# A change to a kernel

A Trainium2 kernel in raw Bass. Each change is traced through the code before it is run; then its result is given, and at the end why.

## The inputs

From the reference program:

~~~python
kernel_name = 'mk_early_fusion_embed_d1_tok_img256_r4_84b7fb'
~~~

The reference program's inputs, by name, type and shape:

~~~text
x: float32 [64, 3, 96, 96]
x_txt: int32 [64, 77]
L0_tok_W: float32 [64, 768]
L0_tok_b: float32 [64]
L0_txt_emb: float32 [64, 128]
L0_txt_W_upd: float32 [128, 128]
L0_txt_b_upd: float32 [128]
L0_txt_W_f: float32 [128, 128]
L0_txt_b_f: float32 [128]
L0_txt_decay_param: float32 [1]
L0_txt_norm_g: float32 [128]
L0_txt_norm_b: float32 [128]
L0_txt_cms_ln_g: float32 [4, 128]
L0_txt_cms_ln_b: float32 [4, 128]
L0_txt_cms_W1: float32 [4, 128, 512]
L0_txt_cms_b1: float32 [4, 512]
L0_txt_cms_W2: float32 [4, 512, 128]
L0_txt_cms_b2: float32 [4, 128]
L0_txt_head_W: float32 [128, 64]
L0_txt_head_b: float32 [64]
L0_attn_fw_W_in: float32 [64, 256]
L0_attn_fw_conv_w: float32 [128, 4]
L0_attn_fw_conv_b: float32 [128]
L0_attn_fw_W_x: float32 [128, 48]
L0_attn_fw_W_dt: float32 [16, 128]
L0_attn_fw_b_dt: float32 [128]
L0_attn_fw_A_log: float32 [128, 16]
L0_attn_fw_D: float32 [128]
L0_attn_fw_W_out: float32 [128, 64]
L0_attn_bw_W_in: float32 [64, 256]
L0_attn_bw_conv_w: float32 [128, 4]
L0_attn_bw_conv_b: float32 [128]
L0_attn_bw_W_x: float32 [128, 48]
L0_attn_bw_W_dt: float32 [16, 128]
L0_attn_bw_b_dt: float32 [128]
L0_attn_bw_A_log: float32 [128, 16]
L0_attn_bw_D: float32 [128]
L0_attn_bw_W_out: float32 [128, 64]
L0_attn_merge_W: float32 [128, 64]
L0_ffn_Wq_pk: float32 [64, 512]
L0_ffn_pk_keys: float32 [2, 64, 8, 32]
L0_ffn_Wq: float32 [64, 512]
L0_ffn_keys_table: float32 [32768, 64]
L0_ffn_values_table: float32 [32768, 64]
L0_ffn_Wo: float32 [512, 64]
~~~

## The kernel

This version passes the check below. Parts that the changes do not touch are left out, as marked.

~~~python
from contextlib import ExitStack
import numpy as np
import concourse.bass as bass
from concourse import mybir
ALU = mybir.AluOpType
ACT = mybir.ActivationFunctionType
AX = mybir.AxisListType
F32 = mybir.dt.float32
BF16 = mybir.dt.bfloat16
I32 = mybir.dt.int32
U32 = mybir.dt.uint32
B = 64
NI, NT = 36, 77
T = NI + NT
KC = 6
E = 64
DM = 128
VOCAB = 64
LAYERS = 4
FC = 4
NS = 16
# ... lines 22 to 27 stand in the diff
TOP = 16
KV = 2 * E
CA, CB = 4 * TOP, 12 * 4
# ... lines 31 to 33 left out
PAIRS = H * TOP
BANK_TOKENS = 512 // H
DENSE = 2
RH = H - DENSE
GP = RH * TOP
LEND = H // DENSE
NB = NK * NK // 128
# ... lines 41 to 48 stand in the diff
SPLIT = 6
LOG_EXP = "natural_log_exp_and_others"
LOG_MAX = 87.0
COLS = ['b_upd', 'b_f', 'norm_g', 'norm_b', 'decay', 'eps', 'iota']
WIDE = [('ident', DM), ('mean128', DM), ('w_upd', DM), ('w_f', DM),
        ('w1', LAYERS * FC * DM), ('w2', LAYERS * FC * DM), ('head_w', E), ('tok_w', KC * E),
        ('ln_g', LAYERS), ('ln_b', LAYERS), ('b1', LAYERS * FC), ('b2', LAYERS),
# ... lines 56 to 61 left out
    at, out = 0, {}
# ... lines 63 to 66 left out
WIDE_AT, WIDE_N = offsets(WIDE)
SLIM_AT, SLIM_N = offsets(SLIM)
class Signal:
    def __init__(self, sem, steps):
        self.sem, self.steps, self.next = sem, steps, 0
    def at(self, b, step):
        return self.sem, b * len(self.steps) + self.steps.index(step) + 1
    def of(self, step):
        assert self.steps[self.next] == step, (self.steps[self.next], step)
        self.next = (self.next + 1) % len(self.steps)
        return self.sem, 1
# ... lines 78 to 96 stand in the diff
        def bank(name):
            return ctx.enter_context(nc.psum_tensor(name, [128, 512], F32))
        def signal(name, steps):
            return Signal(ctx.enter_context(nc.semaphore(name)), steps)
        def sem(name):
            return ctx.enter_context(nc.semaphore(name))
        wide = sb("wide", [128, WIDE_N])
        slim = sb("slim", [64, SLIM_N])
        def W(name):
            a, n = WIDE_AT[name]
            return wide[:, a:a + n]
# ... lines 108 to 110 left out
        def col(name, i=0):
            a, _ = WIDE_AT[name]
            return wide[:, a + i:a + i + 1]
        def scol(name):
            a, _ = SLIM_AT[name]
            return slim[:, a:a + 1]
        ident = W('ident')
        w1 = W('w1').rearrange("p (l c f) -> p l c f", l=LAYERS, c=FC)
        w2 = W('w2').rearrange("p (l c f) -> p l c f", l=LAYERS, c=FC)
        tok_w = W('tok_w').rearrange("p (c e) -> p c e", c=KC)
# ... lines 121 to 129 left out
        xin = sb("xin", [128, 2, KC, NI])
# ... lines 131 to 135 left out
        xe = sb("xe", [128, NT])
        mem_in = sb("mem_in", [128, NT])
        mems = sb("mems", [128, NT])
        xt = sb("xt", [128, NT])
        cen = sb("cen", [128, NT])
        sq = sb("sq", [128, NT])
        lnv = sb("lnv", [128, NT])
        rstd = sb("rstd", [128, NT])
        hn = sb("hn", [128, NT])
        hid = sb("hid", [128, FC, NT])
        decay_e = sb("decay_e", [128, 3])
        hT = sb("hT", [64, T])
# ... lines 148 to 188 left out
        bf_state = state_all[:, :].bitcast(BF16)
        hit = [bf_state[0:T, HITS_AT + q * PAIRS * TOP:HITS_AT + (q + 1) * PAIRS * TOP].rearrange("t (c r) -> t c r", r=TOP)
               for q in range(2)]
        same_key = [bf_state[0:T, d * 2 * NK * TOP:(d + 1) * 2 * NK * TOP].rearrange("t (q k r) -> t q k r", q=2, r=TOP)
                    for d in range(DENSE)]
        rows = sb("rows", [PAIRS, 2, T], I32)
        wsum = sb("wsum", [T, H])
        wrec = sb("wrec", [T, H])
        spread = sb("spread", [PAIRS, 2, T, H])
        qT = sb("qT", [64, 2, H, T])
        top_less = sb("top_less", [T, 2, DENSE])
# ... lines 200 to 222 stand in the diff
        decay_bank = [mix_bank, wide_bank]
        def decay_of(g):
            return decay_bank[g % 2][:, 0:NG * T].rearrange("p (n t) -> p n t", n=NG)
        def decay_cols(g):
            return decay_of(g)[:, :, 0:1]
        flat = mix_bank[0:T, 0:PAIRS]
        found = mix_bank[0:T, PAIRS:PAIRS + DENSE * TOP].rearrange("t (d s) -> t d s", d=DENSE)
        dense_sum = head_bank[1][:, 392:392 + T]
# ... lines 231 to 237 left out
        less_max = sb("less_max", [T, H])
        rrec = sb("rrec", [T, H])
        causal_bf = sb("causal_bf", [128, T], BF16)
# ... lines 241 to 247 stand in the diff
        x_in = [sem(f"x_in{p}") for p in range(2)]
        tok_in = [sem(f"tok_in{p}") for p in range(2)]
        gathered = [sem(f"gathered{c}") for c in range(len(CHUNKS))]
        out_sent = [sem(f"out_sent{p}") for p in range(2)]
        setup_v = sem("setup_v")
        setup_a = sem("setup_a")
        text_v = signal("text_v", ["tokens", "onehot", "mask", "keep", "mem_in", "mems", "x", "center", "scaled", "x_n"]
                        + each("center", "scaled", "h", "x"))
        text_a = signal("text_a", ["embed", "square", "log", "rstd"] + each("square", "log", "rstd", "gelu"))
        text_p = signal("text_p", ["embed", "u", "f", "mean", "var"] + each("mean", "var", "hidden", "out")
# ... lines 258 to 266 left out
        mix_a = signal("mix_a", ["stream", "square", "log", "rstd", "pad", "z", "gate_e", "gate_l", "gate", "dt_pre", "bc",
# ... lines 268 to 270 left out
        mix_p = signal("mix_p", ["mean", "var", "xz", "dt_pre", "bc"]
                       + ["b_f0", "b_f1", "b_f2", "b_f3", "b_b0", "b_b1", "b_b2", "b_b3"]
                       + ["c_f0", "c_f1", "c_f2", "c_f3", "c_b0", "c_b1", "c_b2", "c_b3"]
                       + ["y", "merged", "mean2", "var2", "sims0", "sims1", "heads"])
        key_p = signal("key_p", ["found", "flat", "lend", "rows_turn", "wts_turn"])
# ... lines 276 to 285 stand in the diff
                                 "wsum", "wrec", "wts", "rows"])
        sum_p = signal("sum_p", [f"c{c}" for c in range(len(CHUNKS))])
        sum_a = signal("sum_a", ["low", "high"])
        att_p = signal("att_p", ["sim", "vw", "turn", "out"])
        att_v = signal("att_v", ["max", "less_max", "sum", "rec"])
        att_a = signal("att_a", ["exp", "vw", "probs", "turn", "out"])
# ... lines 292 to 321 left out
        def first(b, n=1):
            return isinstance(b, int) and b < n
        @block.sync
        def _(sp):
            sp.dma_start(wide[:, :], wide_d).then_inc(weights_in, 16)
            sp.dma_start(slim[:, :], slim_d).then_inc(weights_in, 16)
            token_rows = tokens.rearrange("(b o) t -> b o t", o=1)
            def load(b, p):
                sp.dma_start(xin[:, p, :, :], x[b]).then_inc(x_in[p], 16)
# ... lines 331 to 345 stand in the diff
            g.tensor_copy(ident_bf[:, :], ident).then_inc(setup_g, 1)
            g.wait_ge(setup_g, 1)
            g.tensor_copy(causal_bf[:, :], W('causal'))
            g.tensor_scalar(times_nk[:, :], ident, float(NK), None, ALU.mult).then_inc(setup_g, 1)
# ... lines 350 to 354 left out
            g.tensor_copy(pick_key[0:NK, :, :].rearrange("p m (i j) -> p (m i) j", i=2),
                          ident[0:NK, 0:NK].unsqueeze(2).to_broadcast([NK, NK, NK])).then_inc(setup_g, 1)
            g.wait_ge(setup_g, 4)
            g.tensor_copy(pick_key[NK:128, :, :].rearrange("p m (i j) -> p (m i) j", i=2),
                          ident[NK:128, NK:128].unsqueeze(1).to_broadcast([NK, NK, NK])).then_inc(setup_g, 1)
            g.wait_ge(setup_g, 5)
# ... lines 361 to 375 stand in the diff
            gather(1, 1)
            with g.Fori(1, B // 2) as i:
                gather(i * 2, 0)
                gather(i * 2 + 1, 1)
        @block.vector
        def _(v):
            v.memset(xpad[:, :, 0:TAPS - 1], 0.0)
            v.wait_ge(weights_in, 32)
            v.tensor_scalar(a_neg[:, :], W('a_log'), LOG_MAX, None, ALU.min).then_inc(setup_v, 1)
# ... lines 385 to 394 left out
            def text(b, p, k):
                v.wait_ge(tok_in[p], (k + 1) * 16)
                v.tensor_copy(tok_f[:, :], tok_i[:, p, :]).then_inc(*text_v.of("tokens"))
                v.wait_ge(*text_v.at(b, "tokens"))
                if not first(b):
                    v.wait_ge(*text_p.at(b - 1, "embed"))
                v.tensor_scalar(onehot[:, :], tok_f[0:64, :], col('iota')[0:64], None,
                                ALU.is_equal).then_inc(*text_v.of("onehot"))
                v.tensor_scalar(mask[:, :], tok_f[:, :], 0.0, None, ALU.not_equal).then_inc(*text_v.of("mask"))
                v.wait_ge(*text_v.at(b, "mask"))
# ... lines 405 to 418 stand in the diff
                v.tensor_tensor(cen[:, :], xt[:, :], text_bank[:, 0:NT], ALU.subtract).then_inc(*text_v.of("center"))
                yield
                v.wait_ge(*text_a.at(b, "rstd"))
                v.tensor_tensor(hn[:, :], cen[:, :], rstd[:, :], ALU.mult).then_inc(*text_v.of("scaled"))
                v.wait_ge(*text_v.at(b, "scaled"))
                v.tensor_scalar(xt[:, :], hn[:, :], col('norm_g'), col('norm_b'), ALU.mult,
                                ALU.add).then_inc(*text_v.of("x_n"))
                yield
                for i in range(LAYERS):
                    v.wait_ge(*text_p.at(b, f"mean{i}"))
                    v.tensor_tensor(cen[:, :], xt[:, :], text_bank[:, 0:NT],
                                    ALU.subtract).then_inc(*text_v.of(f"center{i}"))
                    yield
                    v.wait_ge(*text_a.at(b, f"rstd{i}"))
                    v.tensor_tensor(sq[:, :], cen[:, :], rstd[:, :], ALU.mult).then_inc(*text_v.of(f"scaled{i}"))
                    v.wait_ge(*text_v.at(b, f"scaled{i}"))
                    v.tensor_scalar(hn[:, :], sq[:, :], col('ln_g', i), col('ln_b', i), ALU.mult,
# ... lines 436 to 442 stand in the diff
                yield
                v.wait_ge(*mix_p.at(b, "mean"))
                v.tensor_tensor(mcen[:, :], hT[:, :], mix_bank[0:64, 0:T], ALU.subtract).then_inc(*mix_v.of("center"))
                yield
                v.wait_ge(*mix_a.at(b, "rstd"))
# ... lines 448 to 450 left out
                v.wait_ge(*mix_a.at(b, "pad"))
# ... lines 452 to 464 left out
                v.wait_ge(*mix_a.at(b, "gate"))
                v.tensor_tensor(act[:, :, :], pre[:, :, :], gate[:, :, :], ALU.mult).then_inc(*mix_v.of("silu"))
                yield
                v.wait_ge(*mix_a.at(b, "bc"))
                v.tensor_copy(bc_parts[:, :, :], xbc[:, :, :]).then_inc(*mix_v.of("bc_hi"))
                for lo, rest, part in ((64, "bc_rest", "bc_mid"), (96, "bc_last", "bc_lo")):
                    v.wait_ge(*mix_v.at(b, "bc_hi" if lo == 64 else "bc_mid"))
# ... lines 472 to 474 left out
                    v.tensor_copy(bc_parts[lo:128, :, :], xbc[lo:128, :, :]).then_inc(*mix_v.of(part))
                v.wait_ge(*mix_a.at(b, "dt_log"))
# ... lines 477 to 485 left out
                def scan(r, g):
                    d = "fb"[r]
                    v.wait_ge(*mix_a.at(b, f"decay_{d}{g}"))
# ... lines 489 to 535 left out
                v.tensor_tensor(h2T[:, p, :], hT[:, :], mix_bank[0:64, 256:256 + T], ALU.add).then_inc(*mix_v.of("h2"))
# ... lines 537 to 541 left out
                v.wait_ge(*mix_a.at(b, "rstd2"))
# ... lines 543 to 545 left out
            def keys(b, p, k):
                groups = [(q, h) for q in range(2) for h in range(H)]
                for q in range(2):
# ... lines 549 to 551 left out
                    if q == 1:
                        ins.then_inc(*den_v.of("own_sims"))
# ... lines 554 to 559 left out
                v.tensor_scalar(top_less[:, :, :], topv[:, :, RH:H, 0], -1.0, None,
                                ALU.mult).then_inc(*den_v.of("top_less"))
# ... lines 562 to 648 left out
                v.tensor_copy(topf[:, 0, RH:H, :], found).then_inc(*key_v.of("found"))
                v.tensor_tensor(vals[:, 0, 0:GP], flat[:, 0:GP], W('head_base')[0:T], ALU.add).then_inc(*key_v.of("rows_f"))
# ... lines 651 to 660 left out
                if not first(b, 2):
                    v.wait_ge(gathered[len(CHUNKS) - 1], (b - 1) * 16 * CHUNKS[-1])
                v.tensor_copy(rows[:, p, :], mix_bank[:, 0:T]).then_inc(*key_v.of("rows"))
                yield
            def dense(b, p, k):
                v.wait_ge(*den_a.at(b, "s"))
                part = [s_parts[:, c, :, :, :].rearrange("t d q k -> t q d k") for c in range(3)]
                v.tensor_copy(part[0], own_sims[:, :, :, :]).then_inc(*den_v.of("hi"))
                v.wait_ge(*den_v.at(b, "hi"))
                v.tensor_tensor(own_sims[:, :, :, :], own_sims[:, :, :, :], part[0], ALU.subtract).then_inc(*den_v.of("rest"))
                v.wait_ge(*den_v.at(b, "rest"))
                v.tensor_copy(part[1], own_sims[:, :, :, :]).then_inc(*den_v.of("mid"))
                v.wait_ge(*den_v.at(b, "mid"))
                v.tensor_tensor(own_sims[:, :, :, :], own_sims[:, :, :, :], part[1], ALU.subtract).then_inc(*den_v.of("last"))
                v.wait_ge(*den_v.at(b, "last"))
                v.tensor_copy(part[2], own_sims[:, :, :, :]).then_inc(*den_v.of("lo"))
                yield
                v.wait_ge(*key_v.at(b, "found"))
                for d in range(DENSE):
                    v.tensor_tensor(same_key[d], topf[:, :, RH + d, :].unsqueeze(2).to_broadcast([T, 2, NK, TOP]),
# ... lines 681 to 697 stand in the diff
                return idle(2 * (len(CHUNKS) - SPLIT))
            def attend(b, p, k):
                yield
                v.wait_ge(*att_p.at(b, "sim"))
                for c in range(2):
                    ins = v.tensor_reduce(rmax[:, 4 * c:4 * c + 4], head_bank[c][0:T, 0:4 * T].rearrange("t (h j) -> t h j", h=4),
# ... lines 704 to 709 left out
                v.tensor_reduce(rsum[:, :], att[:, :, :], AX.X, ALU.add).then_inc(*att_v.of("sum"))
                v.wait_ge(*att_v.at(b, "sum"))
# ... lines 712 to 716 left out
        def _(a):
# ... lines 718 to 723 left out
            def stats(sig, b, cen_ap, sq_ap, lnv_ap, rstd_ap, bank_ap, centre, var_at, names):
                square, log, rstd_name = names
                parts = cen_ap.shape[0]
                a.wait_ge(*centre)
                a.activation(sq_ap, cen_ap, ACT.Square).then_inc(*sig.of(square))
                a.wait_ge(*var_at)
                a.activation(lnv_ap, bank_ap, ACT.Ln, bias=col('eps')[0:parts]).then_inc(*sig.of(log))
# ... lines 731 to 737 stand in the diff
                      mix_v.at(b, f"center{i}"), mix_p.at(b, f"var{i}"), (f"square{i}", f"log{i}", f"rstd{i}"))
            def keep_turned():
                a.wait_ge(fold_p, 1)
                a.activation(wq_turned, mix_bank[:, 0:4 * E].rearrange("p (c e) -> p c e", c=4), ACT.Copy)
                a.activation(out_turned, wide_bank[0:E, 0:2 * DM].rearrange("p (r n) -> p r n", r=2), ACT.Copy)
                a.activation(x_turned, wide_bank[0:RK, 2 * DM:4 * DM].rearrange("p (r n) -> p r n", r=2),
                             ACT.Copy).then_inc(fold_a, 1)
            def keep_folded():
# ... lines 746 to 750 left out
                a.activation(w_xdt[:, :, :], mix_bank[:, DM:3 * DM].rearrange("p (r n) -> p r n", r=2),
                             ACT.Copy).then_inc(fold_a, 1)
            def text(b, p, k):
                if first(b):
                    keep_turned()
                a.wait_ge(*text_p.at(b, "embed"))
                a.activation(xe[:, :], text_bank[:, 0:NT], ACT.Copy).then_inc(*text_a.of("embed"))
# ... lines 758 to 762 left out
                yield
                for i in range(LAYERS):
                    text_stats(b, i)
# ... lines 766 to 772 stand in the diff
                    if first(b) and i == LAYERS - 1:
                        keep_folded()
                    yield
# ... lines 776 to 783 stand in the diff
                yield
                a.wait_ge(*mix_p.at(b, "xz"))
                xz = wide_bank[:, 0:4 * T].rearrange("p (c t) -> p c t", c=4)
                a.activation(xpad[:, :, TAPS - 1:], xz[:, 0:2, :], ACT.Copy).then_inc(*mix_a.of("pad"))
                a.activation(pre[:, 2:4, :], xz[:, 2:4, :], ACT.Copy).then_inc(*mix_a.of("z"))
                yield
                a.wait_ge(*mix_a.at(b, "z"))
                a.wait_ge(*mix_v.at(b, "conv3"))
                a.activation(gate[:, :, :], pre[:, :, :], ACT.Exp, scale=-1.0).then_inc(*mix_a.of("gate_e"))
                a.wait_ge(*mix_a.at(b, "gate_e"))
                a.activation(gate[:, :, :], gate[:, :, :], ACT.Ln, bias=1.0).then_inc(*mix_a.of("gate_l"))
                a.wait_ge(*mix_a.at(b, "gate_l"))
                a.activation(gate[:, :, :], gate[:, :, :], ACT.Exp, scale=-1.0).then_inc(*mix_a.of("gate"))
                yield
                a.wait_ge(*mix_p.at(b, "dt_pre"))
                for r in range(2):
                    ins = a.activation(dtp[:, r, :], mix_bank[:, 256 + r * T:256 + (r + 1) * T], ACT.Identity,
                                       bias=col('b_dt', r))
                ins.then_inc(*mix_a.of("dt_pre"))
                a.wait_ge(*mix_p.at(b, "bc"))
                a.activation(xbc[:, :, :], wide_bank[:, 0:2 * T].rearrange("p (r t) -> p r t", r=2),
                             ACT.Copy).then_inc(*mix_a.of("bc"))
                a.wait_ge(*mix_a.at(b, "dt_pre"))
                a.activation(dtl[:, :, :], dtp[:, :, :], ACT.Abs).then_inc(*mix_a.of("abs"))
                a.wait_ge(*mix_a.at(b, "abs"))
                a.activation(dtl[:, :, :], dtl[:, :, :], ACT.Exp, scale=-1.0).then_inc(*mix_a.of("exp"))
                a.wait_ge(*mix_a.at(b, "exp"))
                a.activation(dtl[:, :, :], dtl[:, :, :], ACT.Ln, bias=1.0).then_inc(*mix_a.of("dt_log"))
                yield
                for q in range(2 * NS // NG):
# ... lines 814 to 821 left out
                    ins.then_inc(*mix_a.of(f"decay_{'fb'[r]}{g}"))
# ... lines 823 to 838 left out
                ins.then_inc(*mix_a.of("heads"))
                yield
            def keys(b, p, k):
# ... lines 842 to 848 left out
                a.activation(vals[:, :, GP:PAIRS], wide_bank[0:T, 0:2 * DENSE * TOP].rearrange("t (v s) -> t v s", v=2),
                             ACT.Copy).then_inc(*key_a.of("lend"))
                yield
                a.wait_ge(*key_p.at(b, "wts_turn"))
                if not first(b, 2):
                    a.wait_ge(*sum_p.at(b - 2, f"c{len(CHUNKS) - 1}"))
# ... lines 855 to 858 left out
            def dense(b, p, k):
                a.wait_ge(*key_v.at(b, "wrec"))
                a.activation(log_sum[:, :], wsum[:, RH:H], ACT.Ln).then_inc(*den_a.of("log"))
                a.wait_ge(*den_a.at(b, "log"))
                for d in range(DENSE):
                    ins = a.activation(less_sum[:, d:d + 1], log_sum[:, d:d + 1], ACT.Identity, scale=-1.0,
                                       bias=top_less[:, 1, d:d + 1])
                ins.then_inc(*den_a.of("less"))
                a.wait_ge(*den_a.at(b, "less"))
                for d in range(DENSE):
                    a.activation(own_sims[:, 0, d, :], own_sims[:, 0, d, :], ACT.Identity, bias=top_less[:, 0, d:d + 1])
                    ins = a.activation(own_sims[:, 1, d, :], own_sims[:, 1, d, :], ACT.Identity, bias=less_sum[:, d:d + 1])
                ins.then_inc(*den_a.of("s"))
                yield
# ... lines 873 to 902 stand in the diff
                        t0, t1 = half * BANK_TOKENS, min(T, (half + 1) * BANK_TOKENS)
                        a.wait_ge(*sum_p.at(b, f"c{c}"))
                        if half == 0 and not first(b):
                            a.wait_ge(*att_p.at(b - 1, "vw"))
                        n = (t1 - t0) // LEND
                        own = kvT[:, 0:RH, t0:t0 + n * LEND].rearrange("p h (k c) -> p h k c", c=LEND)
# ... lines 909 to 925 left out
            def attend(b, p, k):
                yield
                a.wait_ge(*att_v.at(b, "less_max"))
                for h in range(H):
                    ins = a.activation(att[:, h, :], head_bank[h // 4][0:T, (h % 4) * T:(h % 4 + 1) * T], ACT.Exp,
                                       bias=less_max[:, h:h + 1])
                ins.then_inc(*att_a.of("exp"))
                a.wait_ge(*att_p.at(b, "vw"))
                a.activation(vw[:, :, :], head_bank[0][0:T, :].rearrange("t (h e) -> t h e", h=H),
                             ACT.Copy).then_inc(*att_a.of("vw"))
# ... lines 936 to 949 left out
                a.activation(res[:, p, :], head_bank[0][0:T, 0:E], ACT.Copy).then_inc(*att_a.of("out"))
# ... lines 951 to 954 left out
            for p in range(2):
                a.wait_ge(out_sent[p], 16 * B // 2)
        @block.tensor
        def _(t):
            t.wait_ge(weights_in, 32)
            def mm(o, lhsT, rhs, start=True, stop=True):
                return t.matmul(o, lhsT, rhs, start=start, stop=stop)
# ... lines 962 to 969 left out
            def fold_weights(i):
# ... lines 971 to 976 left out
                if i == 2:
                    for r in range(2):
                        mm(mix_bank[:, r * E:(r + 1) * E], out_turned[:, r, :], merge[:, r, :])
                    for r in range(2):
                        ins = mm(mix_bank[:, (1 + r) * DM:(2 + r) * DM], x_turned[:, r, :], w_dt[:, r, :])
                    ins.then_inc(fold_p, 1)
            def text(b, p, k):
# ... lines 984 to 995 stand in the diff
                    mm(text_bank[:, 0:NT], W('mean128'), xt[:, :]).then_inc(*text_p.of(f"mean{i}"))
# ... lines 997 to 1003 stand in the diff
                yield
                mean(0, "x_n")
                yield
                for i in range(LAYERS):
# ... lines 1008 to 1033 stand in the diff
                    t.wait_ge(*ready)
                    t.nop(nofuse=True)
                    mm(mix_bank[0:64, 0:T], S('mean64'), x_ap).then_inc(*mix_p.of(f"mean{i}"))
                def var(i):
                    t.wait_ge(*mix_v.at(b, f"center{i}"))
                    t.wait_ge(*mix_a.at(b, f"square{i}"))
                    t.nop(nofuse=True)
                    mm(mix_bank[0:64, 128:128 + T], S('mean64'), msq[:, :]).then_inc(*mix_p.of(f"var{i}"))
# ... lines 1042 to 1072 left out
                def row_group(c):
# ... lines 1074 to 1076 left out
                    for n in range(NG):
                        w = m * NS + g * NG + n
                        ins = mm(row_bank[g % 2][:, n * T:(n + 1) * T],
# ... lines 1080 to 1086 stand in the diff
                for c in range(2, 6):
                    row_group(c)
                yield
# ... lines 1090 to 1128 left out
            def keys(b, p, k):
                for _ in range(11):
                    yield
                t.wait_ge(*mix_a.at(b, "heads"))
# ... lines 1133 to 1161 left out
                yield
            def dense(b, p, k):
                yield
# ... lines 1165 to 1181 stand in the diff
                    yield
# ... lines 1183 to 1216 stand in the diff
                    t.nop(nofuse=True)
                    for g in range(STARTS[c], STARTS[c] + CHUNKS[c]):
                        if g == STARTS[c] + CHUNKS[c] // 2:
                            yield
# ... lines 1221 to 1227 stand in the diff
            def sums_low(b, p, k):
                return add_rows(b, p, range(SPLIT))
            def sums_high(b, p, k):
                return add_rows(b, p, range(SPLIT, len(CHUNKS)))
            def attend(b, p, k):
# ... lines 1233 to 1257 left out
                mm(head_bank[0][0:T, 0:E], h2T[:, p, :], ident[0:64, 0:64], False, True).then_inc(*att_p.of("out"))
                yield
            schedule(t, TURN_P, text, mix, keys, dense, sums_low, sums_high, attend)
def kernel(**inputs):
# ... lines 1262 to 1310 left out
    slim = {
# ... lines 1312 to 1315 left out
        'tok_b': a['L0_tok_b'][:, None], 'head_b': txt('head_b')[:, None],
    }
    patches = a['x'].reshape(B, 3, 6, 16, 6, 16).transpose(0, 1, 3, 5, 2, 4).reshape(B, KC, 128, NI)
    arrays = {
        'patches': patches.transpose(0, 2, 1, 3), 'tokens': a['x_txt'],
        'wide_w': np.concatenate([wide[n] for n, _ in WIDE], axis=1),
# ... lines 1322 to 1327 stand in the diff
            for name, v in arrays.items()]
    out = nc.dram_tensor("fused", (B, T, E), F32, kind="ExternalOutput").ap()
    fused_embed_kernel(nc, *args, out)
    r = run_bass_kernel_spmd(nc, [arrays], core_ids=[0])
    return r.results[0]["fused"]
~~~

## The check

Each version is built for the chip and then run in the instruction-level simulator with its race detector on. The run must end, and the outputs must be finite and agree with the reference within bounds. A version can fail by a data race, a semaphore race, a deadlock, NaN or inf, wrong values, a read of memory that it has not written, or a refusal by the build. The simulator fills memory that was never written with NaN and refuses most reads of bytes that still belong to an earlier tile.

## Change 1, to the kernel above

~~~diff
--- before.py
+++ after.py
@@ -22,6 +22,7 @@
 RK = 16
 TAPS = 4
 HITS_AT = 2048
+STREAM = (1 + FC) * NT
 NG = 4
 H = 8
 NK = 64
@@ -41,8 +42,7 @@
 UNIT = 2
 UNITS = NB // UNIT
 TILES = [t for t in range(T) if t % LEND != LEND - 1]
-CHUNKS = [10, 10, 10, 9, 9] + [10, 9, 9, 9]
-SLOTS = 6
+CHUNKS = [12] * 4 + [10, 9, 9, 9]
 STARTS = [sum(CHUNKS[:c]) for c in range(len(CHUNKS))]
 HALF = STARTS.index(TILES.index(BANK_TOKENS))
 BUSY_TOKENS = 16
@@ -78,19 +78,17 @@
 class LoopTurn:
     def __init__(self, value, parity):
         self.value, self.parity = value, parity
-TURN_V = """M T D T D M D D D D D D D D D D D D D D D D D D D T M H H M H T M H T H H A A A A T M M T M M M T M M T M M T M T L L T K K L K K K T K L L K K L T K L L K L K T L K L T K L T K K"""
+TURN_V = """M T D D D D D D D T M D D D D D T D D D D D T M D D D H H M D D D T M H H D T A A D D A A D T M M D D T M M D M D T D D M M D T M M D D T M D D D L L T K K L K K K T K L L K K L T K L L K L K T L K L T K L T K K"""
 TURN_A = TURN_V
 TURN_P = TURN_V
 def idle(steps):
     for _ in range(steps):
         yield
-def slot(p, c):
-    return (p * len(CHUNKS) + c) % SLOTS * max(CHUNKS)
 def per_head(*names):
     return [f"{n}{d}" for d in range(DENSE) for n in names]
 def each(*names):
     return [f"{n}{i}" for i in range(LAYERS) for n in names]
-def fused_embed_kernel(nc, x, tokens, wide_d, slim_d, table, out):
+def fused_embed_kernel(nc, x, tokens, wide_d, slim_d, table, dense_d, out):
     with ExitStack() as ctx:
         def sb(name, shape, dt=F32):
             return ctx.enter_context(nc.sbuf_tensor(name, shape, dt))
@@ -200,23 +198,22 @@
         log_sum = sb("log_sum", [T, DENSE])
         less_sum = sb("less_sum", [T, DENSE])
         own_sims = sb("own_sims", [T, 2, DENSE, NK])
-        parts_at, counts_at = 4096 + 3 * DENSE * 2 * NK, 4096 + 3 * DENSE * (2 * NK + T)
-        s_parts = bf_state[0:T, 4096:parts_at].rearrange("t (c d q k) -> t c d q k", c=3, d=DENSE, q=2)
-        partsT = bf_state[:, parts_at:counts_at].rearrange("p (d c t) -> p d c t", d=DENSE, c=3)
-        countsT = bf_state[:, counts_at:counts_at + DENSE * T].rearrange("p (d t) -> p d t", d=DENSE)
+        s_parts = bf_state[0:T, 4096:4096 + 6 * DENSE * NK].rearrange("t (c d q k) -> t c d q k", c=3, d=DENSE, q=2)
+        partsT = sb("partsT", [128, DENSE, 3, T], BF16)
+        countsT = sb("countsT", [128, DENSE, T], BF16)
         ident_bf = sb("ident_bf", [128, 128], BF16)
         times_nk = sb("times_nk", [128, 128], BF16)
         times_rank = sb("times_rank", [128, TOP, T], BF16)
         pick_key = sb("pick_key", [128, NB, 128], BF16)
         dense_w = sb("dense_w", [128, DENSE * NB, T])
-        dense_tab = sb("dense_tab", [128, DENSE * NB, KV])
-        G = sb("G", [PAIRS, SLOTS * max(CHUNKS), KV])
+        dense_tab = sb("dense_tab", [128, NB, KV])
+        G = sb("G", [PAIRS, len(TILES), KV])
         kvT = sb("kvT", [KV, H, T])
         vw = key_work[:, :, :].rearrange("t a b -> t (a b)").rearrange("t (h e) -> t h e", h=H)
         attT = left[:, :, :].rearrange("t g k -> t (g k)")[:, 0:H * T].rearrange("t (h j) -> t h j", h=H)
         rsum = sb("rsum", [T, H])
         res = sb("res", [T, 2, E])
-        text_bank, hidden_bank = bank("text_bank"), bank("hidden_bank")
+        text_bank, dense_bank = bank("text_bank"), bank("dense_bank")
         mix_bank, wide_bank = bank("mix_bank"), bank("wide_bank")
         row_bank = [bank(f"row_bank{i}") for i in range(2)]
         head_bank = [bank(f"head_bank{i}") for i in range(2)]
@@ -241,7 +238,7 @@
         fa = row_bank[0][0:T, 0:2 * PAIRS].rearrange("t (q c) -> t q c", q=2)
         topf = row_bank[1][0:T, 0:2 * PAIRS].rearrange("t (q h s) -> t q h s", q=2, h=H)
         weights_in = sem("weights_in")
-        dense_in = sem("dense_in")
+        tab_in = [sem(f"tab_in{h}") for h in range(2)]
         setup_g = sem("setup_g")
         fold_p = sem("fold_p")
         fold_a = sem("fold_a")
@@ -276,10 +273,11 @@
         key_a = signal("key_a", ["wexp", "lend", "spread"])
         den_v = signal("den_v", ["own_sims", "top_less", "hi", "rest", "mid", "last", "lo"] + per_head("same_key")
                        + [f"w{d}_{u}" for d in range(DENSE) for u in range(UNITS)])
-        den_a = signal("den_a", ["log", "less", "s"] + per_head("turned")
+        den_a = signal("den_a", ["log", "less", "s"] + per_head("parts", "turned")
                        + [f"e{d}_{u}" for d in range(DENSE) for u in range(UNITS)] + per_head("kept"))
-        den_p = signal("den_p", per_head("turned")
-                       + [f"unit{d}_{u}" for d in range(DENSE) for u in range(UNITS)] + per_head("sum"))
+        den_p = signal("den_p", per_head("parts", "turned")
+                       + [f"unit{d}_{u}" for d in range(DENSE) for u in range(UNITS)]
+                       + [f"sum{q}" for q in range(2 * DENSE)])
         key_v = signal("key_v", ["top8", "left", "top16", "index", "index_f", "cand_a", "cand_b", "best8", "cleft",
                                  "best16", "wraw", "pos", "bits", "bits_f", "ranks_a", "ranks_b", "hit0", "pick0",
                                  "hit1", "pick1", "found", "rows_f",
@@ -331,15 +329,29 @@
                 sp.dma_start(tok_i[:, p, :], token_rows[b].to_broadcast([128, NT])).then_inc(tok_in[p], 16)
             load(0, 0)
             load(1, 1)
-            for d in range(DENSE):
-                own_rows = table[(RH + d) * NK * NK:(RH + d + 1) * NK * NK, :].rearrange("(j m i) d -> i j m d", i=2, m=NB)
-                for i in range(2):
-                    sp.dma_start(dense_tab[i * NK:(i + 1) * NK, d * NB:(d + 1) * NB, :], own_rows[i]).then_inc(dense_in, 16)
-            with sp.Fori(0, B // 2 - 1) as i:
+            def quarter(q):
+                h = q % 2
+                sp.dma_start(dense_tab[:, h * NB // 2:(h + 1) * NB // 2, :],
+                             dense_d[q].rearrange("p (m e) -> p m e", m=NB // 2)).then_inc(tab_in[h], 16)
+            def tables(b, more=True):
+                for q in range(2 * DENSE):
+                    if q < 2 * DENSE - 2 or more:
+                        sp.wait_ge(*den_p.at(b, f"sum{q}"))
+                        quarter((q + 2) % (2 * DENSE))
+            def patches(b, p):
+                sp.wait_ge(*text_v.at(b, "tokens"))
+                sp.wait_ge(*text_p.at(b, "stream"))
+                load(b + 2, p)
+            for q in range(2):
+                quarter(q)
+            for p in range(2):
+                patches(p, p)
+            with sp.Fori(0, B // 2 - 2) as i:
                 for p in range(2):
-                    sp.wait_ge(*text_v.at(i * 2 + p, "tokens"))
-                    sp.wait_ge(*text_p.at(i * 2 + p, "stream"))
-                    load(i * 2 + 2 + p, p)
+                    tables(i * 2 + p)
+                    patches(i * 2 + 2 + p, p)
+            for b in range(B - 4, B):
+                tables(b, b < B - 1)
         @block.gpsimd
         def _(g):
             g.wait_ge(weights_in, 32)
@@ -361,15 +373,13 @@
             def gather(b, p):
                 g.wait_ge(*key_v.at(b, "rows"))
                 for c, n in enumerate(CHUNKS):
-                    if c >= SLOTS:
-                        g.wait_ge(*sum_p.at(b, f"c{c - SLOTS}"))
-                    elif not first(b):
-                        g.wait_ge(*sum_p.at(b - 1, f"c{c + len(CHUNKS) - SLOTS}"))
+                    if not first(b):
+                        g.wait_ge(*sum_p.at(b - 1, f"c{c}"))
                     g.nop(nofuse=True)
-                    for j in range(n):
-                        t = TILES[STARTS[c] + j]
+                    for j in range(STARTS[c], STARTS[c] + n):
+                        t = TILES[j]
                         g.indirect_dma_start(
-                            out=G[:, slot(p, c) + j, :], out_offset=None, in_=table,
+                            out=G[:, j, :], out_offset=None, in_=table,
                             in_offset=bass.IndirectOffsetOnAxis(ap=rows[:, p, t:t + 1], axis=0)
                         ).then_inc(gathered[c], 16)
             gather(0, 0)
@@ -405,14 +415,14 @@
                 v.tensor_scalar(keep[:, :], mask[:, :], decay_less, 1.0, ALU.mult, ALU.add).then_inc(*text_v.of("keep"))
                 yield
                 v.wait_ge(*text_p.at(b, "u"))
-                v.scalar_tensor_tensor(out=mem_in[:, :], in0=text_bank[:, 128:128 + NT], scalar=col('b_upd'),
+                v.scalar_tensor_tensor(out=mem_in[:, :], in0=text_bank[:, 0:NT], scalar=col('b_upd'),
                                        in1=mask[:, :], op0=ALU.add, op1=ALU.mult).then_inc(*text_v.of("mem_in"))
                 v.wait_ge(*text_v.at(b, "mem_in"))
                 v.tensor_tensor_scan(mems[:, :], keep[:, :], mem_in[:, :], 0.0, ALU.mult,
                                      ALU.add).then_inc(*text_v.of("mems"))
                 yield
                 v.wait_ge(*text_p.at(b, "f"))
-                v.scalar_tensor_tensor(out=xt[:, :], in0=text_bank[:, 256:256 + NT], scalar=col('b_f'), in1=xe[:, :],
+                v.scalar_tensor_tensor(out=xt[:, :], in0=text_bank[:, 0:NT], scalar=col('b_f'), in1=xe[:, :],
                                        op0=ALU.add, op1=ALU.add).then_inc(*text_v.of("x"))
                 yield
                 v.wait_ge(*text_p.at(b, "mean"))
@@ -436,7 +446,7 @@
                                     ALU.add).then_inc(*text_v.of(f"h{i}"))
                     yield
                     v.wait_ge(*text_p.at(b, f"out{i}"))
-                    v.scalar_tensor_tensor(out=xt[:, :], in0=text_bank[:, 256:256 + NT], scalar=col('b2', i),
+                    v.scalar_tensor_tensor(out=xt[:, :], in0=text_bank[:, 0:NT], scalar=col('b2', i),
                                            in1=xt[:, :], op0=ALU.add, op1=ALU.add).then_inc(*text_v.of(f"x{i}"))
                     yield
             def mix(b, p, k):
@@ -681,17 +691,16 @@
                                     W('iota64')[0:T].unsqueeze(1).unsqueeze(3).to_broadcast([T, 2, NK, TOP]),
                                     ALU.is_equal).then_inc(*den_v.of(f"same_key{d}"))
                     yield
-                for d in range(DENSE):
+                for d in range(2 * DENSE):
                     yield
                 for d in range(DENSE):
                     for u in range(UNITS):
-                        z = row_bank[u % 2][:, 0:UNIT * T].rearrange("p (n t) -> p n t", n=UNIT)
+                        z = dense_bank[:, 0:UNIT * T].rearrange("p (n t) -> p n t", n=UNIT)
                         part = dense_w[:, d * NB + UNIT * u:d * NB + UNIT * (u + 1), :]
                         v.wait_ge(*den_a.at(b, f"e{d}_{u}"))
                         v.scalar_tensor_tensor(out=part, in0=z, scalar=float(TOP), in1=part, op0=ALU.is_gt,
                                                op1=ALU.mult).then_inc(*den_v.of(f"w{d}_{u}"))
-                        if u % 2 == 1:
-                            yield
+                        yield
             def sums_low(b, p, k):
                 return idle(2 * SPLIT)
             def sums_high(b, p, k):
@@ -731,7 +740,7 @@
                 a.wait_ge(*sig.at(b, log))
                 a.activation(rstd_ap, lnv_ap, ACT.Exp, scale=-0.5).then_inc(*sig.of(rstd_name))
             def text_stats(b, i):
-                stats(text_a, b, cen[:, :], sq[:, :], lnv[:, :], rstd[:, :], text_bank[:, 128:128 + NT],
+                stats(text_a, b, cen[:, :], sq[:, :], lnv[:, :], rstd[:, :], text_bank[:, 0:NT],
                       text_v.at(b, f"center{i}"), text_p.at(b, f"var{i}"), (f"square{i}", f"log{i}", f"rstd{i}"))
             def mix_stats(b, i):
                 stats(mix_a, b, mcen[:, :], msq[:, :], mlnv[:, :], mrstd[:, :], mix_bank[0:64, 128:128 + T],
@@ -766,7 +775,7 @@
                     yield
                     a.wait_ge(*text_p.at(b, f"hidden{i}"))
                     for c in range(FC):
-                        ins = a.activation(hid[:, c, :], hidden_bank[:, c * NT:(c + 1) * NT], ACT.Gelu,
+                        ins = a.activation(hid[:, c, :], text_bank[:, (1 + c) * NT:(2 + c) * NT], ACT.Gelu,
                                            bias=col('b1', i * FC + c))
                     ins.then_inc(*text_a.of(f"gelu{i}"))
                     a.preload_act_table_set(LOG_EXP)
@@ -776,8 +785,8 @@
                     yield
             def mix(b, p, k):
                 a.wait_ge(*text_p.at(b, "stream"))
-                a.activation(hT[:, 0:NI], hidden_bank[0:64, 384:384 + NI], ACT.Identity, bias=scol('tok_b'))
-                a.activation(hT[:, NI:T], hidden_bank[0:64, 384 + NI:384 + T], ACT.Identity,
+                a.activation(hT[:, 0:NI], text_bank[0:64, STREAM:STREAM + NI], ACT.Identity, bias=scol('tok_b'))
+                a.activation(hT[:, NI:T], text_bank[0:64, STREAM + NI:STREAM + T], ACT.Identity,
                              bias=scol('head_b')).then_inc(*mix_a.of("stream"))
                 yield
                 mix_stats(b, "")
@@ -873,30 +882,32 @@
                 for d in range(DENSE):
                     yield
                 for d in range(DENSE):
+                    a.wait_ge(*den_p.at(b, f"parts{d}"))
+                    a.activation(partsT[:, d, :, :], dense_bank[:, 0:3 * T].rearrange("p (c t) -> p c t", c=3),
+                                 ACT.Copy).then_inc(*den_a.of(f"parts{d}"))
+                    yield
                     a.wait_ge(*den_p.at(b, f"turned{d}"))
-                    a.activation(partsT[:, d, :, :], row_bank[0][:, 0:3 * T].rearrange("p (c t) -> p c t", c=3), ACT.Copy)
                     for q in range(2):
                         ins = a.activation(countsT[q * NK:(q + 1) * NK, d, :],
-                                           row_bank[1][q * NK:(q + 1) * NK, q * T:(q + 1) * T], ACT.Copy)
+                                           dense_bank[q * NK:(q + 1) * NK, q * T:(q + 1) * T], ACT.Copy)
                     ins.then_inc(*den_a.of(f"turned{d}"))
                     yield
                 if not first(b):
-                    a.wait_ge(*den_p.at(b - 1, f"sum{DENSE - 1}"))
+                    a.wait_ge(*den_p.at(b - 1, f"sum{2 * DENSE - 1}"))
                 for d in range(DENSE):
                     for u in range(UNITS):
                         a.wait_ge(*den_p.at(b, f"unit{d}_{u}"))
                         a.activation(dense_w[:, d * NB + UNIT * u:d * NB + UNIT * (u + 1), :],
-                                     row_bank[u % 2][:, UNIT * T:2 * UNIT * T].rearrange("p (n t) -> p n t", n=UNIT),
+                                     dense_bank[:, UNIT * T:2 * UNIT * T].rearrange("p (n t) -> p n t", n=UNIT),
                                      ACT.Exp).then_inc(*den_a.of(f"e{d}_{u}"))
-                        if u % 2 == 1:
-                            yield
+                        yield
             def copy_sums(b, chunks):
                 for c in chunks:
-                    if c < DENSE:
+                    if c in (0, 2):
                         if c == 0 and not first(b):
                             a.wait_ge(*att_p.at(b - 1, "out"))
-                        a.wait_ge(*den_p.at(b, f"sum{c}"))
-                        a.activation(kvT[:, RH + c, :], dense_sum, ACT.Copy).then_inc(*den_a.of(f"kept{c}"))
+                        a.wait_ge(*den_p.at(b, f"sum{c + 1}"))
+                        a.activation(kvT[:, RH + c // 2, :], dense_sum, ACT.Copy).then_inc(*den_a.of(f"kept{c // 2}"))
                     yield
                     if c in (HALF - 1, len(CHUNKS) - 1):
                         half = c // HALF
@@ -984,12 +995,14 @@
                 if first(b):
                     turn_weights()
                 t.wait_ge(*text_v.at(b, "onehot"))
+                if not first(b):
+                    t.wait_ge(*mix_a.at(b - 1, "stream"))
                 mm(text_bank[:, 0:NT], S('emb'), onehot[:, :]).then_inc(*text_p.of("embed"))
                 t.wait_ge(*text_a.at(b, "embed"))
-                mm(text_bank[:, 128:128 + NT], W('w_upd'), xe[:, :]).then_inc(*text_p.of("u"))
+                mm(text_bank[:, 0:NT], W('w_upd'), xe[:, :]).then_inc(*text_p.of("u"))
                 yield
                 t.wait_ge(*text_v.at(b, "mems"))
-                mm(text_bank[:, 256:256 + NT], W('w_f'), mems[:, :]).then_inc(*text_p.of("f"))
+                mm(text_bank[:, 0:NT], W('w_f'), mems[:, :]).then_inc(*text_p.of("f"))
                 yield
                 def mean(i, ready):
                     t.wait_ge(*text_v.at(b, ready))
@@ -997,7 +1010,7 @@
                 def var(i):
                     t.wait_ge(*text_v.at(b, f"center{i}"))
                     t.wait_ge(*text_a.at(b, f"square{i}"))
-                    mm(text_bank[:, 128:128 + NT], W('mean128'), sq[:, :]).then_inc(*text_p.of(f"var{i}"))
+                    mm(text_bank[:, 0:NT], W('mean128'), sq[:, :]).then_inc(*text_p.of(f"var{i}"))
                 mean("", "x")
                 yield
                 var("")
@@ -1008,26 +1021,25 @@
                     var(i)
                     yield
                     t.wait_ge(*text_v.at(b, f"h{i}"))
-                    if i == 0 and not first(b):
-                        t.wait_ge(*mix_a.at(b - 1, "stream"))
                     for c in range(FC):
-                        ins = mm(hidden_bank[:, c * NT:(c + 1) * NT], w1[:, i, c, :], hn[:, :])
+                        ins = mm(text_bank[:, (1 + c) * NT:(2 + c) * NT], w1[:, i, c, :], hn[:, :])
                     ins.then_inc(*text_p.of(f"hidden{i}"))
                     if first(b):
                         fold_weights(i)
                     t.wait_ge(*text_a.at(b, f"gelu{i}"))
                     for c in range(FC):
-                        ins = mm(text_bank[:, 256:256 + NT], w2[:, i, c, :], hid[:, c, :], c == 0, c == FC - 1)
+                        ins = mm(text_bank[:, 0:NT], w2[:, i, c, :], hid[:, c, :], c == 0, c == FC - 1)
                     ins.then_inc(*text_p.of(f"out{i}"))
                     yield
                     if i < LAYERS - 1:
                         mean(i + 1, f"x{i}")
                         yield
                 t.wait_ge(x_in[p], (k + 1) * 16)
+                t.wait_ge(*text_v.at(b, f"x{LAYERS - 1}"))
+                t.nop(nofuse=True)
                 for c in range(KC):
-                    mm(hidden_bank[0:64, 384:384 + NI], tok_w[:, c, :], xin[:, p, c, :], c == 0, c == KC - 1)
-                t.wait_ge(*text_v.at(b, f"x{LAYERS - 1}"))
-                mm(hidden_bank[0:64, 384 + NI:384 + T], W('head_w'), xt[:, :]).then_inc(*text_p.of("stream"))
+                    mm(text_bank[0:64, STREAM:STREAM + NI], tok_w[:, c, :], xin[:, p, c, :], c == 0, c == KC - 1)
+                mm(text_bank[0:64, STREAM + NI:STREAM + T], W('head_w'), xt[:, :]).then_inc(*text_p.of("stream"))
                 yield
             def mix(b, p, k):
                 def mean(i, x_ap, ready):
@@ -1080,7 +1092,7 @@
                                  own_row[:, w:w + 1].to_broadcast([128, 128]), bc_parts[:, r, :])
                     ins.then_inc(*mix_p.of(name(c)))
                 if not first(b):
-                    t.wait_ge(*den_v.at(b - 1, f"w{DENSE - 1}_{UNITS - 1}"))
+                    t.wait_ge(*den_a.at(b - 1, f"turned{DENSE - 1}"))
                 row_group(0)
                 row_group(1)
                 yield
@@ -1165,17 +1177,21 @@
                 for d in range(DENSE):
                     yield
                 for d in range(DENSE):
-                    if d == 0:
-                        t.wait_ge(*den_v.at(b, f"same_key{DENSE - 1}"))
-                    else:
+                    if d > 0:
                         t.wait_ge(*den_a.at(b, f"turned{d - 1}"))
+                    t.wait_ge(*den_v.at(b, "lo"))
                     t.nop(nofuse=True)
                     for c in range(3):
-                        mm(row_bank[0][:, c * T:(c + 1) * T], s_parts[:, c, d, :, :].rearrange("t q k -> t (q k)"),
-                           ident_bf[0:T, 0:T])
+                        ins = mm(dense_bank[:, c * T:(c + 1) * T], s_parts[:, c, d, :, :].rearrange("t q k -> t (q k)"),
+                                 ident_bf[0:T, 0:T])
+                    ins.then_inc(*den_p.of(f"parts{d}"))
+                    yield
+                    t.wait_ge(*den_v.at(b, f"same_key{d}"))
+                    t.wait_ge(*den_a.at(b, f"parts{d}"))
+                    t.nop(nofuse=True)
                     for q in range(2):
                         for r in range(TOP):
-                            ins = mm(row_bank[1][:, q * T:(q + 1) * T],
+                            ins = mm(dense_bank[:, q * T:(q + 1) * T],
                                      same_key[d].rearrange("t q k r -> t (q k) r")[:, :, r],
                                      ident_bf[0:T, 0:T] if q == 0 else times_rank[0:T, r, :], r == 0, r == TOP - 1)
                     ins.then_inc(*den_p.of(f"turned{d}"))
@@ -1183,34 +1199,36 @@
                 t.wait_ge(*den_a.at(b, f"turned{DENSE - 1}"))
                 for d in range(DENSE):
                     for u in range(UNITS):
-                        if u >= 2 or d > 0:
-                            t.wait_ge(*den_v.at(b, f"w{d}_{u - 2}" if u >= 2 else f"w{d - 1}_{UNITS - 2 + u}"))
+                        if u > 0 or d > 0:
+                            t.wait_ge(*den_v.at(b, f"w{d}_{u - 1}" if u > 0 else f"w{d - 1}_{UNITS - 1}"))
                         t.nop(nofuse=True)
                         for n in range(UNIT):
                             m = UNIT * u + n
-                            mm(row_bank[u % 2][:, n * T:(n + 1) * T], pick_key[:, m, :], countsT[:, d, :])
+                            mm(dense_bank[:, n * T:(n + 1) * T], pick_key[:, m, :], countsT[:, d, :])
                             for c in range(3):
-                                ins = mm(row_bank[u % 2][:, (UNIT + n) * T:(UNIT + n + 1) * T], pick_key[:, m, :],
+                                ins = mm(dense_bank[:, (UNIT + n) * T:(UNIT + n + 1) * T], pick_key[:, m, :],
                                          partsT[:, d, c, :], c == 0, c == 2)
                         ins.then_inc(*den_p.of(f"unit{d}_{u}"))
-                        if u % 2 == 1:
-                            yield
+                        yield
             def add_rows(b, p, chunks):
                 for c in chunks:
                     if c == 0:
                         t.wait_ge(*key_a.at(b, "spread"))
                         if not first(b):
                             t.wait_ge(*att_a.at(b - 1, "out"))
-                        else:
-                            t.wait_ge(dense_in, 32 * DENSE)
-                    if c < DENSE:
-                        t.wait_ge(*den_v.at(b, f"w{c}_{UNITS - 1}"))
-                        if c > 0:
-                            t.wait_ge(*den_a.at(b, f"kept{c - 1}"))
-                        t.nop(nofuse=True)
-                        for m in range(c * NB, (c + 1) * NB):
-                            ins = mm(dense_sum, dense_tab[:, m, :], dense_w[:, m, :], m == c * NB, m == (c + 1) * NB - 1)
-                        ins.then_inc(*den_p.of(f"sum{c}"))
+                    if c in (0, 2):
+                        d = c // 2
+                        t.wait_ge(*den_v.at(b, f"w{d}_{UNITS - 1}"))
+                        if d > 0:
+                            t.wait_ge(*den_a.at(b, f"kept{d - 1}"))
+                        for h in range(2):
+                            t.wait_ge(tab_in[h], (b * DENSE + d + 1) * 16)
+                            t.nop(nofuse=True)
+                            for m in range(NB // 2):
+                                ins = mm(dense_sum, dense_tab[:, h * NB // 2 + m, :],
+                                         dense_w[:, d * NB + h * NB // 2 + m, :], h == 0 and m == 0,
+                                         h == 1 and m == NB // 2 - 1)
+                            ins.then_inc(*den_p.of(f"sum{2 * d + h}"))
                     if c == HALF:
                         t.wait_ge(*den_a.at(b, f"kept{DENSE - 1}"))
                     t.wait_ge(gathered[c], (b + 1) * 16 * CHUNKS[c])
@@ -1221,7 +1239,7 @@
                         j = TILES[g]
                         o = j % BANK_TOKENS * H
                         n = min(BUSY_TOKENS, BANK_TOKENS - j % BANK_TOKENS, T - j)
-                        ins = mm(head_bank[j // BANK_TOKENS][:, o:o + n * H], G[:, slot(p, c) + g - STARTS[c], :],
+                        ins = mm(head_bank[j // BANK_TOKENS][:, o:o + n * H], G[:, g, :],
                                  spread[:, p, j:j + n, :].rearrange("p t h -> p (t h)"))
                     ins.then_inc(*sum_p.of(f"c{c}"))
                     yield
@@ -1322,6 +1340,8 @@
         'slim_w': np.concatenate([slim[n] for n, _ in SLIM], axis=1),
         'table': np.concatenate([a['L0_ffn_keys_table'], a['L0_ffn_values_table']], axis=1),
     }
+    own_rows = arrays['table'][RH * NK * NK:].reshape(DENSE, NK, 2, NB // 2, 2, KV)
+    arrays['dense_rows'] = own_rows.transpose(0, 2, 4, 1, 3, 5).reshape(2 * DENSE, 128, -1)
     arrays = {name: np.ascontiguousarray(value) for name, value in arrays.items()}
     nc = bacc.Bacc("TRN2", target_bir_lowering=False, num_devices=1)
     args = [nc.dram_tensor(name, v.shape, mybir.dt.from_np(v.dtype), kind="ExternalInput").ap()
~~~

### Trace

1. The hunks, in order.
 - `STREAM=(1+FC)*NT=385`. `CHUNKS` becomes `[12]*4+[10,9,9,9]`; `SLOTS` and `slot()` go.
 - `TURN_V` is reordered.
 - A `dense_d` argument is added.
 - `partsT` and `countsT` leave `bf_state`; `dense_tab` is halved; `G` holds all `len(TILES)` tiles.
 - `hidden_bank` becomes `dense_bank`, and `dense_in` becomes `tab_in[2]`.
 - `den_a` and `den_p` gain `parts`, and `den_p` gains four sums.
 - The sync queue streams table quarters, and gather waits change.
 - All text matmuls share `text_bank`, and dense units use one bank.
 - `row_group(0)` waits on `turned1` of b-1.
 - The host builds `dense_rows`.

2. Chunk constants. T=113, LEND=4: 28 groups of 3 plus t=112 gives 85 tiles. The chunks sum to 48+37=85. STARTS is 0,12,24,36,48,58,67,76. `TILES.index(64)` is 48, so HALF=4. The halves end at c=3 (3//4=0) and c=7 (7//4=1). The mid-chunk yield at +6, +5 or +4 occurs once per chunk.

3. Does the turn string match the yields? Dense on vector yields 1+2+4+32=39. Scalar yields 1+2+4+32, and tensor 1+2+4+32. Counting D in the string gives 7,5,5,3,3,1,2,1,2,1,1,2,1,2,3 = 39. L is 12 = 2*SPLIT, H is 4 = 2*(8-6). T (17), M (15), A (4) and the tail match the old string. The first seven D steps, through `turned1`, precede the second M.

4. Signal order. `per_head("parts","turned")` gives parts0, turned0, parts1, turned1, which is the order on tensor and on scalar. Then come units, then sum0..3, issued at chunks 0 and 2, both in sums_low, before the next turn's D. The kept signals at `c//2` follow the e signals.

5. Text bank. Columns are 0:77, hidden 77:385, stream 385:498, within 512.
 - `embed` is read by scalar; `u` waits `text_a embed`.
 - `u` is read for mem_in; `f` waits `mems`, later on vector.
 - `f` is read for x; the mean waits x. The var waits center, the mean's reader.
 - The var is read by Ln; the next mean waits x_n, which follows rstd, hence the Ln.
 - Hidden waits `h{i}`, past rstd; `out` waits `gelu`; the next mean waits `x{i}`.
 - Stream now waits `x3` before its first token matmul, so vector is not reading the bank.

   The Trainium skill's page on PSUM says two engines in one bank and quadrant collide even at different columns; each pair here is serialised.

6. Could the next `embed` overwrite stream, or deadlock? It waits `mix_a.at(b - 1, "stream")`. That increment is in mix's first M step on scalar, and M opens the turn before T. It needs only the previous turn's text. This closes both. The old wait before hidden 0 is replaced by this earlier one.

7. Dense bank. Widths are 339, 226 and 452, all within 512. `parts0` of b follows tensor's own wait for `w1_15` of b-1 inside sum 2 of the previous turn, so old readers are finished. The counts matmuls wait `den_a parts{d}`; d=1 waits `turned0`; unit 0 waits `turned1`; every later unit waits the preceding w. Vector's w waits e, so scalar and vector never read the bank together. Within a unit each accumulation group finishes before the next start, so clearing the bank's bits harms nothing.

8. What did the removed wait on `w1_15` before `row_group(0)` protect? It covered z in `row_bank`, now elsewhere; `topf` in `row_bank[1]`, read by same_key; and the `bf_state` views. `turned1` on scalar follows `den_p turned1`, which waited `same_key1`, so `topf` is free. `s_parts` and `same_key` are read by tensor only up to `turned1`. Vector's first write into the state waits the `mix_p` increment of `row_group(0)`, which tensor issues behind its wait on `turned1`. `partsT` and `countsT`, live during the scans, now have their own memory. Their rewrite for b+1 waits that batch's `parts`/`turned`, and tensor's matmuls complete in program order, past the earlier units.

9. `dense_w`: the first e waits `sum3` of b-1, the last reader. Its sums wait `w{d}_15`.

10. Table quarters. Half h takes quarters h, then 2+h. `sum{q}` releases half q%2 and loads (q+2)%4: sum0→2, sum1→3, sum2→0, sum3→1. Tensor's target is (2b+d+1)*16: for b=0, 16 then 32; for b=63, 2016 then 2048. The last table call skips two loads, so each half gets 2+63*2=128 loads, and 128*16=2048. One transfer per semaphore is in flight, because the next is issued only after a sum that waited for the previous one.

11. Host layout: row j*64+half*32+mm*2+i, transposed to (d,half,i,j,mm,e), gives partition i*64+j and slot half*16+mm, as the old `(j m i)` pattern did. Dictionary order puts `dense_rows` after `table`, matching the parameters.

12. Can the sync queue stall? The prologue loads batches 0..3. The loop of 30 calls `tables(2i+p)` then loads 2i+4+p, up to 63; the tail covers tables 60..63. `tables(b)` ends in turn b+2's L, and the load for b+4 is needed two turns later. `patches(b+1)` before `tables(b)` needs an earlier turn's stream. No cycle.

13. Sum bank. `dense_sum` at 392:505 lies in `head_bank[1]`. Chunks 0..3 write `head_bank[0]`, so nothing breaks the group across sum0 and sum1. Sum 2 waits `kept0`; chunk 4 waits `kept1`. Scalar reads after sum1 and sum3, matching `sum{c + 1}`. The kvT write keeps its wait on `att_p out`.

14. Gather. Chunk c of b waits `sum_p(b-1,c)`, the previous reader of the same G slices and the consumer of `gathered[c]` at its full count. Are earlier chunks done reading `rows[p]` when vector rewrites it for b, given only the last chunk's wait? Tensor waited all `gathered[c]` of b-2 by H of that turn, before keys' row transpose in K, which the `rows` copy presumably awaits; its wait line is left out. High sums of b-1 come in the next turn's H, a turn before the high sums of b need the last gathers, so no deadlock.

15. Space: G grows 12800 bytes, dense_tab shrinks 16384, the two new tiles take 1356+452. The total falls by 1776. PSUM stays at eight banks.

16. The riskiest new access is the state scan running beside dense work; it closes on `turned1` and the relocation of `partsT` and `countsT`. The single text bank closes on `mix_a stream`. No fault was found, so the forecast is a pass, with residual risk in left-out lines.

Verdict before the run: it passes the check (chance of passing: 87 in 100).

### Result

The version passed the check.

## Why change 1 passed

A near version failed with a data race:

~~~text
PsumBankConflict: PSUM bank conflict (core 0): DVE READ(text_bank) and the earlier PE WRITE(text_bank) both use PSUM bank 0, partitions 0-31, and nothing orders them: the earlier instruction is PE instruction #67 and engine DVE is only synchronized with PE instructions through #61.
Prior Instruction I-6903 :  PE Matmult out=[dt.float32@text_bank_set+385:[[512, 64], [1, 36]]] in=[dt.float32@xin_set+180:[[432, 128], [1, 36]], dt.float32@wide_set+4992:[[7502, 128], [1, 64]]] start_tensor_calc=False stop_tensor_calc=True tile_size=(128, 64) tile_position=(0, 0) 
[cut]
~~~

From that version to this one:

~~~diff
--- before.py
+++ after.py
@@ -1036,7 +1036,8 @@
                         yield
                 t.wait_ge(x_in[p], (k + 1) * 16)
+                t.wait_ge(*text_v.at(b, f"x{LAYERS - 1}"))
+                t.nop(nofuse=True)
                 for c in range(KC):
                     mm(text_bank[0:64, STREAM:STREAM + NI], tok_w[:, c, :], xin[:, p, c, :], c == 0, c == KC - 1)
-                t.wait_ge(*text_v.at(b, f"x{LAYERS - 1}"))
                 mm(text_bank[0:64, STREAM + NI:STREAM + T], W('head_w'), xt[:, :]).then_inc(*text_p.of("stream"))
                 yield
~~~

The risk sits in the merged `text_bank`. Before the change, the token matmuls wrote `hidden_bank[0:64, 384:384 + NI]`, while vector read out3 from `text_bank`. These were separate banks, so the wait on `x3` could stand after the token matmuls. Now both use one bank: vector's `x3` reads columns 0:77 and the token matmuls write from column 385.

This version puts `t.wait_ge(*text_v.at(b, f"x{LAYERS - 1}"))` ahead of the six matmuls. The near version had it after them. Its message names a Matmult at `text_bank_set+385` reading `xin_set+180`, that is p=0, c=5 (5*36), the last of the six. Vector was synchronized through PE #61, and #67 is six later. The vector read is likely the `x3` `scalar_tensor_tensor`, which waits on `out3`, though the message prints no vector operands.

The deciding rule is in the message and on the Trainium skill's PSUM page: two engines on one bank and quadrant must be ordered, even at different columns. The passing run shows no conflict in the simulator; the chip was not run. By that page, the near version's overlap could also raise a collision there.

The trace in hindsight. The forecast was right. Step 5 decided it: "Stream now waits `x3` before its first token matmul", with the different-column collision rule. Step 10 has one false value: "for b=63, 2016 then 2048". The expression `(b * DENSE + d + 1) * 16` gives 127*16=2032, then 128*16=2048; the total of 128 loads per half stands. Step 1's "`den_p` gains four sums" is loose: `per_head("sum")` already gave two, so the list goes from two sums to four.

Steps 3, 6, 8 and 12 lean on left-out scheduling code, step 8 also on unseen lines that write the state, and step 14 says "presumably awaits" about an unseen wait. The pass settles those doubts for the simulator.

To carry over. When two PSUM tensors are merged into one bank, list each engine's reads of the whole bank and check that the next matmul into any of its columns waits for the last of them; a wait placed for a data operand may have to move ahead of earlier matmuls.
